# A change to a kernel

A Trainium2 kernel in raw Bass. Each change is traced through the code before it is run; then its result is given, and at the end why.

## The inputs

The reference program's inputs, by name, type and shape:

~~~text
x: float32 [8, 128, 128]
ctx_768: float32 [8, 128, 96]
mask_BxS_bf1: bool [8, 128]
mask_BxS2_bf1: bool [8, 128]
mask_BxS2_bk0: bool [8, 128]
L0_attn_Wq: float32 [128, 1024]
L0_attn_Wk: float32 [128, 1024]
L0_attn_Wv: float32 [128, 1024]
L0_attn_Wo: float32 [1024, 128]
L0_xattn_Wq: float32 [128, 512]
L0_xattn_Wk: float32 [96, 512]
L0_xattn_Wv: float32 [96, 512]
L0_xattn_Wout: float32 [512, 128]
L0_xattn_bout: float32 [128]
L0_ffn_router_w: float32 [8, 128]
L0_ffn_w1: float32 [8, 128, 512]
L0_ffn_b1: float32 [8, 512]
L0_ffn_w2: float32 [8, 512, 128]
L0_ffn_b2: float32 [8, 128]
L1_attn_Wq: float32 [16, 128, 64]
L1_attn_Wk: float32 [16, 128, 64]
L1_attn_Wv: float32 [16, 128, 64]
L1_attn_proj_w: float32 [128, 1024]
L1_attn_proj_b: float32 [128]
L1_xattn_Wq: float32 [128, 128]
L1_xattn_Wk: float32 [96, 128]
L1_xattn_Wv: float32 [96, 128]
L1_xattn_W_film_in: float32 [128, 256]
L1_xattn_b_film_in: float32 [256]
L1_xattn_W_film_out: float32 [128, 256]
L1_xattn_b_film_out: float32 [256]
L1_xattn_g_norm_in: float32 [128]
L1_xattn_b_norm_in: float32 [128]
L1_xattn_g_norm_out: float32 [128]
L1_xattn_b_norm_out: float32 [128]
L1_xattn_g_ffn: float32 [128]
L1_xattn_b_ffn: float32 [128]
L1_xattn_W1: float32 [128, 512]
L1_xattn_b1: float32 [512]
L1_xattn_W2: float32 [512, 128]
L1_xattn_b2: float32 [128]
L1_xattn_log_dt: float32 [128]
L1_xattn_A_re: float32 [128, 64]
L1_xattn_A_im: float32 [128, 64]
L1_xattn_C_re: float32 [128, 64]
L1_xattn_C_im: float32 [128, 64]
L1_xattn_D_skip: float32 [128]
L1_xattn_mod_gate: float32 []
L1_ffn_wqkv: float32 [2, 128, 1536]
L1_ffn_q_scale: float32 [2, 64]
L1_ffn_k_scale: float32 [2, 64]
L1_ffn_wo: float32 [2, 512, 128]
L1_ffn_ln_g: float32 [2, 128]
L1_ffn_ln_b: float32 [2, 128]
L1_ffn_w1: float32 [2, 128, 682]
L1_ffn_b1: float32 [2, 682]
L1_ffn_w2: float32 [2, 341, 128]
L1_ffn_b2: float32 [2, 128]
L2_attn_Wq: float32 [128, 128]
L2_attn_bq: float32 [128]
L2_attn_Wk: float32 [128, 128]
L2_attn_bk: float32 [128]
L2_attn_Wv: float32 [128, 128]
L2_attn_bv: float32 [128]
L2_attn_Wo: float32 [128, 128]
L2_attn_bo: float32 [128]
L2_attn_rel_k_emb: float32 [257, 8]
L2_attn_rel_v_emb: float32 [257, 8]
L2_xattn_Wq: float32 [128, 128]
L2_xattn_Wk: float32 [96, 128]
L2_xattn_Wv: float32 [96, 128]
L2_xattn_Wo: float32 [128, 128]
L2_ffn_gate_w: float32 [128, 8]
L2_ffn_w1: float32 [8, 128, 512]
L2_ffn_w2: float32 [8, 512, 128]
L3_attn_Wq_down: float32 [128, 1024]
L3_attn_Wk_down: float32 [128, 1024]
L3_attn_Wv_down: float32 [128, 1024]
L3_attn_Wq_up_c: float32 [64, 4]
L3_attn_Wq_up_e: float32 [64, 4]
L3_attn_Wk_up_c: float32 [64, 4]
L3_attn_Wk_up_e: float32 [64, 4]
L3_attn_Wv_up: float32 [64, 8]
L3_attn_Wc: float32 [128, 128]
L3_xattn_ln_x_g: float32 [96]
L3_xattn_ln_x_b: float32 [96]
L3_xattn_ln_l_g: float32 [128]
L3_xattn_ln_l_b: float32 [128]
L3_xattn_qn_g: float32 [64]
L3_xattn_kn_g: float32 [64]
L3_xattn_Wq: float32 [128, 128]
L3_xattn_Wkv: float32 [256, 96]
L3_xattn_Wlkv: float32 [256, 128]
L3_xattn_Wo: float32 [128, 128]
L3_xattn_bo: float32 [128]
L3_ffn_w_g: float32 [128, 8]
L3_ffn_c_fc: float32 [8, 128, 512]
L3_ffn_c_proj: float32 [8, 512, 128]
~~~

## The kernel

This version passes the check below. Parts that the changes do not touch are left out, as marked.

~~~python
import itertools
from contextlib import ExitStack
import numpy as np
import concourse.bass as bass
from concourse import mybir
LAYERS = (0, 1, 2, 3, 4, 5, 6, 7, 8, 9, 10, 11)
ALU = mybir.AluOpType
ACT = mybir.ActivationFunctionType
F32 = mybir.dt.float32
BF16 = mybir.dt.bfloat16
AX_X = mybir.AxisListType.X
ds = bass.ds
P = 128
# ... lines 14 to 47 left out
class Core:
# ... lines 49 to 67 left out
    def take_masks(self, dve):
        dve.wait_ge(self.inputs_loaded, 64)
        self.nc.vector.tensor_copy(self.text_on[:, :], self.text_bytes[:, :])
        self.nc.vector.tensor_scalar(self.key_bias[:, :], self.mask_bytes[:, 0:B * P], 1.0, FAR, ALU.subtract, ALU.mult)
# ... lines 72 to 77 stand in the diff
        m = Marks(self.ln_sem[engine], names, self.ln_passed[engine])
        self.ln_passed[engine] += len(m.names)
# ... lines 80 to 93 left out
def for_heads(bias, n=4):
    return bias.unsqueeze(1).broadcast_to([bias.shape[0], n, bias.shape[1]])
def layer_l0_xattn(core, tag, w):
    nc, ps, norm = core.nc, core.ps, NormInBlock(core)
    H, K = 8, 64
    CH = H * K // P
    S_BANKS, T_BANKS, F_BANKS, O_BANKS = (0, 1), (2, 3), (4, 5), (6, 7)
# ... lines 101 to 112 left out
        core.count(n) for n in (
            "ones_set", "x_out", "x_biased", "bank_filled", "bank_emptied", "attn_scores", "attn_tops", "attn_shifted",
            "attn_turned", "attn_exped", "attn_valued", "attn_inverse", "attn_normed", "attn_added"))
# ... lines 116 to 126 left out
    with nc.Block(tag, no_gpsimd_drain=True) as block:
        @block.gpsimd
        def _(pool):
# ... lines 130 to 133 left out
            for h in range(2):
                pool.wait_ge(norm.xn.sem, norm.batch(norm.xn, B // 2 * (h + 1) - 1))
                xs = core.x[:, B // 2 * h:B // 2 * (h + 1), :]
                nc.gpsimd.tensor_tensor(xs, xs, bo.unsqueeze(1).broadcast_to([P, B // 2, D]), ALU.add) \
# ... lines 138 to 140 left out
        def _(pe):
# ... lines 142 to 163 left out
            for fill in first:
                if fill == ("v", 0):
                    norm.pe(pe, 0, O_BANKS[0])
# ... lines 167 to 169 left out
            norm.pe(pe, 1, O_BANKS[1])
            for n in TURNS:
                if 0 <= n < B:
                    for par in range(2):
# ... lines 174 to 176 left out
                        for i in range(CH):
                            t = nc.tensor.transpose(ps[T_BANKS[par]][:, i * P:(i + 1) * P],
                                                    shift[:, par, i * P:(i + 1) * P], core.ident[:, :])
# ... lines 180 to 221 left out
        def _(act):
# ... lines 223 to 237 left out
            for fill in first:
                if fill == ("q", 0, 0):
                    act.wait_ge(norm.turned.sem, norm.half(norm.turned, 0))
                    nc.scalar.copy(core.xnT[:, half(0)], ps[O_BANKS[0]][:, :]).then_inc(x_out.sem, x_out.up())
# ... lines 242 to 253 left out
        def _(dve):
# ... lines 255 to 257 left out
            nc.vector.tensor_copy(core.xnT[:, half(1)], ps[O_BANKS[1]][:, :]).then_inc(x_out.sem, x_out.up())
# ... lines 259 to 296 left out
class NormInBlock:
    EVENTS = ("stats", "aggr", "eps", "rstd", "xn", "turned")
    def __init__(self, core, src=None, out=None, earlier=None):
        self.core, self.nc = core, core.nc
# ... lines 301 to 310 left out
        nc, core, half = self.nc, self.core, B // 2
# ... lines 312 to 321 left out
        core, half = self.core, B // 2
# ... lines 323 to 333 left out
        core, half = self.core, B // 2
# ... lines 335 to 338 left out
    def pe(self, pe, h, bank):
        for b in range(B // 2 * h, B // 2 * (h + 1)):
            pe.wait_ge(self.xn.sem, self.batch(self.xn, b))
            t = self.nc.tensor.transpose(self.core.ps[bank][:, b % 4 * P:(b % 4 + 1) * P], self.out[:, b, :],
                                         self.core.ident[:, :])
        t.then_inc(self.turned.sem, self.turned.up())
class SmallHeads:
# ... lines 346 to 348 left out
    def __init__(self, core, c, wo, more=None, o=None):
        self.core, self.nc, self.wo = core, core.nc, wo
# ... lines 351 to 382 left out
    def pe_masks(self, pe, p, bias):
        for n in (2 * p, 2 * p + 1):
            on, mask = bias(p // 2, n % 4)
            self.nc.tensor.matmul(self.by_head(self.core.ps[n % 4][:, :]), on, mask, start=True, stop=False)
    def pe_turn(self, pe, p):
        for n in (2 * p, 2 * p + 1):
# ... lines 389 to 391 left out
            for i in range(4):
                t = self.nc.tensor.transpose(self.core.ps[4 + n % 2][:, i * P:(i + 1) * P],
                                             self.shift[:, n % 4, i * P:(i + 1) * P], self.core.ident[:, :])
# ... lines 395 to 407 left out
    def pe_back(self, pe, b, bank):
        for j in range(4):
            t = self.nc.tensor.transpose(self.core.ps[bank][:, j * P:(j + 1) * P],
                                         self.oT[:, j * P:(j + 1) * P], self.core.ident[:, :])
        t.then_inc(self.back.sem, self.back.up())
    def pe_turn_out(self, pe, b, bank):
        self.nc.tensor.transpose(self.core.ps[bank][:, 0:P], self.o_of(b).rearrange("p h d -> p (h d)"),
                                 self.core.ident[:, :]).then_inc(self.turned_out.sem, self.turned_out.up())
    def pe_project(self, pe, b, bank):
# ... lines 417 to 424 stand in the diff
                pe.wait_ge(self.normed.sem, self.normed.at((p - 4) // 2))
                self.pe_turn_out(pe, (p - 4) // 2, 7)
            if p + 2 < self.STEPS:
                before_scores(p + 2)
                self.pe_free(pe, p + 2)
                self.pe_masks(pe, p + 2, bias)
                self.pe_products(pe, p + 2, False, True)
            if p % 2 and 0 <= (p - 3) // 2 < B:
                b = (p - 3) // 2
                pe.wait_ge(self.outs.sem, self.outs.at(b))
                if b > 0:
                    pe.wait_ge(self.added.sem, self.added.at(b - 1))
                self.pe_back(pe, b, 7)
            if 1 <= p <= self.STEPS:
                self.pe_values(pe, p - 1)
            if p % 2 == 0 and 0 <= (p - 4) // 2 < B:
                self.pe_project(pe, (p - 4) // 2, 7)
# ... lines 442 to 446 left out
    def dve_shift(self, dve, p):
        for n in (2 * p, 2 * p + 1):
            dve.wait_ge(self.tops.sem, self.tops.at(n))
            self.nc.vector.tensor_tensor(self.by_head(self.shift[:, n % 4, :]), self.by_head(self.core.ps[n % 4][:, :]),
                                         self.top[:, n % 4, :].unsqueeze(2).broadcast_to([P, 4, P]), ALU.add) \
                .then_inc(self.shifted.sem, self.shifted.up())
    def dve_norm(self, dve, b, bank):
# ... lines 454 to 457 left out
        self.nc.vector.tensor_tensor(self.o_of(b), o[:, :, 0:8],
                                     self.inv[:, b % 2, :].unsqueeze(2).broadcast_to([P, 16, 8]), ALU.mult) \
# ... lines 460 to 496 left out
def layer_l2_xattn(core, tag, w):
    nc, ps, norm = core.nc, core.ps, NormInBlock(core)
# ... lines 499 to 503 left out
        core.count(n) for n in ("ones_set", "keys_made", "values_made", "keys_out", "keys_read",
                                                "keys_out1", "values_out", "x_out", "queries_made", "queries_out"))
    half = lambda h: slice(h * BANK, h * BANK + BANK)
    made = lambda bank: ps[bank][:, :].rearrange("p (b h d) -> p b h d", b=4, h=16)
    with nc.Block(tag, no_gpsimd_drain=True) as block:
# ... lines 509 to 518 left out
        def _(pe):
# ... lines 520 to 534 left out
            def before_scores(p):
# ... lines 536 to 539 left out
                    pe.wait_ge(values_out.sem, values_out.at(1))
                if p == 8:
                    pe.wait_ge(keys_out1.sem, keys_out1.at(3))
# ... lines 543 to 549 stand in the diff
            act.wait_ge(*core.w_loaded[tag])
            act.wait_ge(keys_made.sem, keys_made.at(0))
            for i in range(4):
# ... lines 553 to 576 left out
def layer_l3_attn(core, tag, w):
    nc, ps, norm = core.nc, core.ps, NormInBlock(core)
# ... lines 579 to 586 left out
    (ones_set, eff_made, eff_out, x_out, made, rotated, k_summed, q_summed, keys_out, values_made, values_out) = (
        core.count(n) for n in ("ones_set", "eff_made", "eff_out", "x_out", "made", "rotated",
                                                "k_summed", "q_summed", "keys_out", "values_made", "values_out"))
    half = lambda h: slice(h * BANK, h * BANK + BANK)
    ORDER = (("k", eff_k[:, 0, :]), ("ks", eff_k[:, 1, :]), ("q", eff_q[:, 0, :]), ("qs", eff_q[:, 1, :]))
    with nc.Block(tag, no_gpsimd_drain=True) as block:
# ... lines 593 to 605 left out
        def _(pe):
# ... lines 607 to 633 left out
            def before_scores(p):
# ... lines 635 to 637 left out
                    pe.wait_ge(rotated.sem, rotated.at(3))
                if p in (0, 8):
# ... lines 640 to 646 stand in the diff
            act.wait_ge(*core.w_loaded[tag])
            for n, eff in enumerate((eff_q, eff_k)):
# ... lines 649 to 668 left out
        def _(dve):
# ... lines 670 to 673 left out
            def rotate(h):
                for n, (name, table) in enumerate((("k", cos), ("ks", sin), ("q", cos), ("qs", sin))):
                    dve.wait_ge(made.sem, made.at(4 * h + n))
                    nc.vector.tensor_tensor(rope[name][:, half(h)].rearrange("p (b t) -> p b t", t=P),
                                            ps[4 * h + n][:, :].rearrange("p (b t) -> p b t", t=P),
                                            table.unsqueeze(1).broadcast_to([P, 4, P]), ALU.mult) \
# ... lines 680 to 696 left out
        self.core, self.nc, self.tag = core, core.nc, tag
# ... lines 698 to 700 left out
        self.picks, self.before = [c.take(B, 8) for _ in range(2)], [c.take(B, 8) for _ in range(2)]
# ... lines 702 to 708 left out
    def pe(self, pe):
        for b in range(B):
            mm = self.nc.tensor.matmul(self.scores()[:, b * 8:(b + 1) * 8], self.core.xnT[:, b * P:(b + 1) * P], self.wr,
                                       start=True, stop=True)
        mm.then_inc(self.scored.sem, self.scored.up())
# ... lines 714 to 825 left out
def mixture(core, tag, c, w1, w2, act_func, route, aside=None):
    nc, ps, x, norm = core.nc, core.ps, core.x, NormInBlock(core)
# ... lines 828 to 830 left out
    UP_BANKS, Y_BANKS = (0, 1, 2, 3), (4, 5, 6)
# ... lines 832 to 837 left out
    with nc.Block(tag, no_gpsimd_drain=True) as block:
# ... lines 839 to 855 left out
        def _(pe):
            def up(u):
# ... lines 858 to 860 left out
                for i in range(HC):
                    if u > 0:
                        pe.wait_ge(up_out.sem, up_out.at((u - 1) * HC + i))
                    nc.tensor.matmul(ps[UP_BANKS[i]][:, :], wa[e % 2][:, i * P:(i + 1) * P], core.xnT[:, half(h)],
                                     start=True, stop=True).then_inc(up_made.sem, up_made.up())
            def down(u):
# ... lines 867 to 870 left out
                for t in range(4):
                    for i in range(HC):
# ... lines 873 to 878 stand in the diff
            pe.wait_ge(x_out.sem, x_out.at(1))
            route.pe(pe)
            for u in range(UNITS + 1):
                if u < UNITS:
                    up(u)
                if u == COUNTS_AT:
# ... lines 885 to 890 stand in the diff
            act.wait_ge(norm.turned.sem, norm.half(norm.turned, 0))
            nc.scalar.copy(core.xnT[:, half(0)], ps[Y_BANKS[0]][:, :]).then_inc(x_out.sem, x_out.up())
            route.act(act)
            core.load_table(act_func)
            for u in range(UNITS):
                if u >= 2:
                    act.wait_ge(down_made.sem, down_made.at(u - 2))
                for i in range(HC):
                    act.wait_ge(up_made.sem, up_made.at(u * HC + i))
                    nc.scalar.activation(hT[u % 2][:, i, :], ps[UP_BANKS[i]][:, :], act_func) \
# ... lines 901 to 927 left out
def over_experts(col):
    return col.unsqueeze(2).broadcast_to([P, B, 8])
# ... lines 930 to 955 left out
def layer_l3_ffn(core, tag, w, w1, w2):
    nc, ps, x, norm = core.nc, core.ps, core.x, NormInBlock(core)
# ... lines 958 to 965 left out
    UP_BANKS, Y_BANKS = (0, 1, 2, 3), (4, 5, 6)
# ... lines 967 to 970 left out
    made, back = [c.take(3, D) for _ in range(FIRST, LAST)], c.take(2 * B, D)
# ... lines 972 to 982 left out
    with nc.Block(tag, no_gpsimd_drain=True) as block:
# ... lines 984 to 1030 left out
        def _(pe):
            def up(j):
# ... lines 1033 to 1035 left out
                for i in range(HC):
                    if j > 0:
                        pe.wait_ge(up_out.sem, up_out.at((j - 1) * HC + i))
                    nc.tensor.matmul(ps[UP_BANKS[i]][:, 0:N(j)], wa[:, e, i * P:(i + 1) * P], tokens,
# ... lines 1040 to 1051 left out
            def turn(g):
# ... lines 1053 to 1057 left out
                else:
                    pe.wait_ge(emptied.sem, emptied.at(0))
# ... lines 1060 to 1065 stand in the diff
            pe.wait_ge(x_out.sem, x_out.at(1))
            route.pe(pe)
            for j in range(A):
# ... lines 1069 to 1086 left out
        def _(act):
# ... lines 1088 to 1097 left out
            for j in range(len(jobs)):
# ... lines 1099 to 1105 left out
                for i in range(HC):
                    act.wait_ge(up_made.sem, up_made.at(j * HC + i))
                    nc.scalar.activation(hT[j % 2][:, i, 0:N(j)], ps[UP_BANKS[i]][:, 0:N(j)], ACT.Gelu) \
# ... lines 1109 to 1166 left out
def layer_l0_ffn(core, tag, w, w1, w2):
    nc, ps, norm = core.nc, core.ps, NormInBlock(core)
# ... lines 1169 to 1182 left out
    UP_BANKS, DOWN_BANKS, TURN_BANK, OUT_BANKS = (0, 1, 2), (3, 4), 5, (6, 7)
# ... lines 1184 to 1187 left out
        core.count(n) for n in (
            "route_chain", "route_logits", "route_shifted", "route_exp", "route_by_token", "route_by_expert",
            "route_chosen", "route_gates", "route_picks", "route_counts", "x_out", "rows_loaded", "attn_tops",
            "attn_shifted", "attn_scores", "qk_out", "attn_projected", "attn_exped", "attn_valued", "attn_outs",
            "bank_filled", "bank_emptied", "attn_turned", "attn_added"))
# ... lines 1193 to 1196 left out
    with nc.Block(tag, no_gpsimd_drain=True) as block:
# ... lines 1198 to 1206 left out
        def _(pool):
            for h in range(2):
                norm.pool(pool, h)
            pool.wait_ge(weighed.sem, weighed.at(3))
# ... lines 1211 to 1223 stand in the diff
            nc.tensor.matmul(ps[3][:, 0:64], tri, flat(mask), start=True, stop=True).then_inc(counted.sem, counted.up())
            for b in range(B):
# ... lines 1226 to 1229 left out
                nc.tensor.matmul(ps[UP_BANKS[b % 3]][:, 0:E * CAP], core.xn[:, b, :],
# ... lines 1231 to 1235 left out
            def turn(task):
# ... lines 1237 to 1245 left out
                for i in range(4):
                    src = (scored if kind == "given" else yT)[:, 4 * h + i, first:last, :].rearrange("p e c -> p (e c)")
                    t = nc.tensor.transpose(ps[TURN_BANK][0:CAP * (last - first), i * P:(i + 1) * P], src,
                                            core.ident[:, :])
                t.then_inc(filled.sem, filled.up())
            for e in range(E + 3):
                if e < E:
                    for i in range(HC):
# ... lines 1254 to 1256 left out
                        nc.tensor.matmul(ps[UP_BANKS[m % 3]][:, 0:N], wa[:, e, i * P:(i + 1) * P],
# ... lines 1258 to 1281 left out
        def _(act):
# ... lines 1283 to 1288 left out
            for b in range(B):
                act.wait_ge(gathered.sem, gathered.at(b))
                nc.scalar.copy(taken[:, :, b, :], ps[UP_BANKS[b % 3]][:, 0:E * CAP].rearrange("p (e c) -> p e c", e=E)) \
                    .then_inc(copied.sem, copied.up())
            for e in range(E):
                if e >= 2:
                    act.wait_ge(down.sem, down.at(e - 2))
                for i in range(HC):
                    m = HC * e + i
                    act.wait_ge(up.sem, up.at(m))
                    nc.scalar.activation(hT[e % 2][:, i, :], ps[UP_BANKS[m % 3]][:, 0:N], ACT.Gelu,
                                         bias=b1[:, e, i:i + 1]).then_inc(gelu.sem, gelu.up())
        @block.vector
        def _(dve):
# ... lines 1303 to 1323 left out
            spread_out = lambda a, n: flat(a)[:, by_two(n)].unsqueeze(2).broadcast_to([P, 2 * E, CAP])
# ... lines 1325 to 1356 left out
def layer_l0_attn(core, tag, w):
    nc, ps, norm = core.nc, core.ps, NormInBlock(core)
# ... lines 1359 to 1361 left out
    both = c.take(2 * CH, D)
    ek, ekT, us, gg, mm = c.take(CH, P), c.take(CH * P), c.take(CH * P), c.take(CH, D), c.take(D)
    top, tot, inv = c.take(2, CH), c.take(2, CH), c.take(2, CH)
    K_BANKS, T_BANKS, U_BANKS, G_BANKS = (0, 1), (2, 3), (4, 5), (6, 7)
# ... lines 1366 to 1370 left out
        core.count(n) for n in (
            "x_out", "keys_out1", "keys_out", "keys_made", "attn_tops", "attn_exped", "attn_turned", "qk_out",
            "exped_left", "queries_made", "queries_out", "attn_shifted", "attn_scores", "attn_inverse", "attn_normed",
            "attn_valued", "attn_outs", "attn_projected", "attn_added"))
    with nc.Block(tag, no_gpsimd_drain=True) as block:
# ... lines 1376 to 1451 left out
        def _(act):
            def exps(b):
                for n in range(2):
                    act.wait_ge(tops.sem, tops.at(2 * b + n))
                    for i in range(4):
                        j = 4 * n + i
                        e = nc.scalar.activation(ek[:, j, :], ps[K_BANKS[n]][:, i * P:(i + 1) * P], ACT.Exp,
                                                 bias=top[:, b % 2, j:j + 1], accum_out=tot[:, b % 2, j:j + 1])
# ... lines 1460 to 1481 left out
        def _(dve):
# ... lines 1483 to 1493 left out
            for s in range(B + 2):
# ... lines 1495 to 1506 left out
                if 0 <= s - 1 < B:
                    dve.wait_ge(inverse.sem, inverse.at(s - 1))
                    for n in range(2):
                        dve.wait_ge(heads_made.sem, heads_made.at(2 * (s - 1) + n))
                        nc.vector.tensor_tensor(gg[:, chunks(n), :], by_chunk(ps[G_BANKS[n]][:, :]),
                                                inv[:, (s - 1) % 2, chunks(n)].unsqueeze(2).broadcast_to([P, 4, P]),
# ... lines 1513 to 1519 left out
def layer_l1_attn(core, tag, w):
    nc, ps, norm = core.nc, core.ps, NormInBlock(core)
    H, K, UNITS, STEPS = 16, 64, B // 2, 2 * B
    S_BANKS, T_BANKS, F_BANKS, O_BANKS = (0, 1), (2, 3), (4, 5), (6, 7)
# ... lines 1524 to 1539 left out
        core.count(n) for n in (
            "ones_set", "x_out", "bank_filled", "bank_emptied", "v_stored", "v_loaded0", "v_loaded1",
            "attn_scores", "attn_tops", "attn_shifted", "attn_turned", "attn_exped", "attn_valued", "attn_inverse",
            "attn_normed", "attn_added"))
# ... lines 1544 to 1556 left out
    with nc.Block(tag, no_gpsimd_drain=True) as block:
# ... lines 1558 to 1583 left out
        def _(pe):
# ... lines 1585 to 1590 left out
            def project(u, m):
# ... lines 1592 to 1596 left out
                else:
                    weight, first = (wq, 4 * (m - 4)) if m < 8 else (wk, 4 * (m - 8))
                    for i in range(4):
                        for n in range(2):
                            t = nc.tensor.matmul(
                                tokens(out[rows(n), i * P:(i + 1) * P]), weight[:, (first + i) * K:(first + i + 1) * K],
# ... lines 1603 to 1608 stand in the diff
                if 0 <= n < STEPS:
                    for i in range(2):
# ... lines 1611 to 1613 left out
                        for j in range(4):
                            t = nc.tensor.transpose(ps[T_BANKS[i]][:, j * P:(j + 1) * P],
                                                    shift[:, i, j * P:(j + 1) * P], core.ident[:, :])
# ... lines 1617 to 1643 left out
                if n == -5:
                    norm.pe(pe, 1, O_BANKS[1])
                if 0 <= n < STEPS:
# ... lines 1647 to 1651 left out
                    for i in range(2):
# ... lines 1653 to 1655 left out
                        for j in range(4):
                            t = nc.tensor.matmul(ps[O_BANKS[i]][:, j * (K + 1):(j + 1) * (K + 1)], prob[:, 4 * i + j, :],
                                                 vaug[:, b % 4, 8 * i + n % 2 * 4 + j, :], start=True, stop=True)
                        t.then_inc(valued.sem, valued.up())
                if 0 <= n - 1 < STEPS:
                    pe.wait_ge(normed.sem, normed.at(2 * (n - 1) + 1))
                    out = bank()
                    for j in range(4):
                        t = nc.tensor.transpose(out[:, j * P:(j + 1) * P], o[:, (n - 1) % 2, j, :], core.ident[:, :])
                    t.then_inc(filled.sem, filled.up())
                if finished(n) is not None:
                    pe.wait_ge(emptied.sem, emptied.at(place["yT", finished(n), 1]))
                    out = bank()
                    for i in range(2):
                        t = nc.tensor.transpose(out[:, i * P:(i + 1) * P], yT[:, i, :], core.ident[:, :])
                    t.then_inc(filled.sem, filled.up())
        @block.scalar
        def _(act):
# ... lines 1674 to 1694 left out
            nc.scalar.copy(core.xnT[:, half(0)], ps[O_BANKS[0]][:, :]).then_inc(x_out.sem, x_out.up())
            for n in TURNS:
# ... lines 1697 to 1701 left out
                if finished(n) is not None:
                    for i in range(2):
                        nc.scalar.activation(yT[:, :, rows(i)], tokens(bank()[:, 0:P]), ACT.Identity, bias=bp) \
# ... lines 1705 to 1718 left out
        def _(dve):
# ... lines 1720 to 1722 left out
            nc.vector.tensor_copy(core.xnT[:, half(1)], ps[O_BANKS[1]][:, :]).then_inc(x_out.sem, x_out.up())
# ... lines 1724 to 1749 left out
        super().__init__(core, out=out)
        self.first, self.chained = core.count("norm_first"), core.count("chained")
    def pool(self, pool, h):
        core, tt, rows = self.core, self.nc.gpsimd.tensor_tensor, slice(B // 2 * h, B // 2 * (h + 1))
# ... lines 1754 to 1763 left out
def layer_l3_xattn(core, tag, w):
    nc, ps = core.nc, core.ps
# ... lines 1766 to 1791 left out
        core.count(n) for n in (
            "ones_set", "qk_turned", "keys_out1", "keys_made", "values_made", "values_out", "squared", "reduced",
            "summed", "rooted", "united", "turned_half", "keys_out", "x_out", "x_biased", "qk_made", "made_squared",
            "made_reduced", "made_clamped", "made_rooted", "added_half", "keys_read", "queries_out", "queries_made",
            "qk_out", "attn_scores", "attn_tops", "attn_shifted", "attn_turned", "attn_exped", "attn_valued",
            "attn_inverse", "attn_normed", "attn_turned_out", "attn_outT", "attn_projected", "attn_added"))
    TURNS = range(-2, STEPS + 1)
    with nc.Block(tag, no_gpsimd_drain=True) as block:
        @block.gpsimd
        def _(pool):
# ... lines 1802 to 1809 left out
            for s in range(STEPS):
                pool.wait_ge(made_clamped.sem, made_clamped.at(s))
                nc.gpsimd.tensor_tensor(rn2, ss2, power[:, 0:8], ALU.pow).then_inc(made_rooted.sem, made_rooted.up())
                if s < 2:
                    pool.wait_ge(norm.xn.sem, norm.batch(norm.xn, B - 1))
                    xs = core.x[:, in_half(s), :]
                    nc.gpsimd.tensor_tensor(xs, xs, bo.unsqueeze(1).broadcast_to([P, B // 2, D]), ALU.add) \
                        .then_inc(biased.sem, biased.up())
        @block.tensor
        def _(pe):
            for n in range(2):
                for b in range(B // 2 * n, B // 2 * (n + 1)):
                    t = nc.tensor.transpose(ps[n][0:CTX, b % 4 * P:(b % 4 + 1) * P], core.ctxk[:, b, :], core.ident[:, :])
# ... lines 1823 to 1844 left out
            def make_values(s):
                if s > 0:
                    pe.wait_ge(queries_out.sem, queries_out.at(2 * (s - 1) + 1))
                for b in range(2 * s, 2 * s + 2):
                    t = nc.tensor.matmul(ps[5][:, b % 2 * P:(b % 2 + 1) * P], latT[:, b * P:(b + 1) * P], wvl,
# ... lines 1850 to 1855 stand in the diff
                    if s > 0:
                        pe.wait_ge(shifted.sem, shifted.at(2 * (s - 1) + 1))
# ... lines 1858 to 1866 left out
                if 0 <= s + 1 < STEPS:
                    pe.wait_ge(made_normed.sem, made_normed.at(s + 1))
                    pe.wait_ge(lat_values_out.sem, lat_values_out.at(s + 1))
                    for i in range(4):
                        t = nc.tensor.transpose(ps[5][:, i * P:(i + 1) * P], qk[:, i, :], core.ident[:, :])
# ... lines 1872 to 1874 left out
                if s == -1:
                    pe.wait_ge(keys_normed.sem, keys_normed.at(1))
                    for n in range(2):
                        for b in range(B // 2 * n, B // 2 * (n + 1)):
                            t = nc.tensor.transpose(ps[n][:, b % 4 * P:(b % 4 + 1) * P], normed_keys[:, b, :], core.ident[:, :])
                        t.then_inc(keys_turned.sem, keys_turned.up())
                if 0 <= s - 1 < STEPS:
# ... lines 1882 to 1884 left out
                    for i in range(2):
                        t = nc.tensor.transpose(ps[7][:, i * P:(i + 1) * P], o[:, i, :], core.ident[:, :])
                    t.then_inc(turned_out.sem, turned_out.up())
                if 0 <= s < STEPS:
                    for h in range(H):
# ... lines 1890 to 1894 left out
                        for i in range(4):
                            t = nc.tensor.transpose(ps[2 + h][:, i * P:(i + 1) * P], shift[:, h, i * P:(i + 1) * P],
                                                    core.ident[:, :])
# ... lines 1898 to 1918 left out
        def _(act):
            core.load_table(ACT.Exp)
            act.wait_ge(*core.w_loaded[tag])
            for n in range(2):
                act.wait_ge(context_turned.sem, context_turned.at(n))
                nc.scalar.activation(cnT[0:CTX, half(n)], ps[n][0:CTX, :], ACT.Identity, bias=bx[0:CTX], scale=gx[0:CTX]) \
# ... lines 1925 to 1934 left out
            for h in range(2):
                act.wait_ge(norm.turned.sem, norm.half(norm.turned, h))
                nc.scalar.activation(latT[:, half(h)], ps[6 + h][:, :], ACT.Identity, bias=bl, scale=gl) \
# ... lines 1938 to 1973 left out
        def _(dve):
# ... lines 1975 to 1984 left out
            def spread(rn):
                return rn.unsqueeze(2).broadcast_to([P, 8, K])
            for s in TURNS:
                if 0 <= s - 1 < STEPS:
# ... lines 1989 to 1992 left out
                    nc.vector.tensor_tensor(by_head(flat(o)), out[:, :, 0:K], inv.unsqueeze(2).broadcast_to([P, 4, K]),
# ... lines 1994 to 2000 left out
                if 0 <= s < STEPS:
# ... lines 2002 to 2005 left out
                    for h in range(H):
                        dve.wait_ge(tops.sem, tops.at(2 * s + h))
                        nc.vector.tensor_tensor(by_key(shift[:, h, :]), by_key(ps[h][:, :]),
                                                top[:, h, :].unsqueeze(2).broadcast_to([P, 2, 2 * P]), ALU.add) \
# ... lines 2010 to 2033 left out
def layer_l2_attn(core, tag, w):
    nc, ps, norm = core.nc, core.ps, NormInBlock(core)
# ... lines 2036 to 2060 left out
        core.count(n) for n in ("ones_set", "x_out", "queries_made", "keys_made", "values_made", "masked_out",
                                "queries_out", "keys_read", "keys_out", "values_out", "rel_made", "rel_out_act",
                                "rel_out_dve", "x_biased", "relv_made", "relv_act", "relv_dve", "relv_back",
                                "relv_inverse", "relv_normed", "relv_summed"))
    half = lambda h: slice(h * BANK, h * BANK + BANK)
    with nc.Block(tag, no_gpsimd_drain=True) as block:
        @block.gpsimd
        def _(pool):
# ... lines 2069 to 2080 left out
            nc.gpsimd.tensor_tensor(core.x[:, :, :], core.x[:, :, :], bo.unsqueeze(1).broadcast_to([P, B, D]),
# ... lines 2082 to 2084 left out
                nc.gpsimd.tensor_tensor(sm.o_of(b), sm.o_of(b), part[:, b % 2, :, :], ALU.add) \
                    .then_inc(relv_summed.sem, relv_summed.up())
# ... lines 2087 to 2092 stand in the diff
                pe.wait_ge(x_out.sem, x_out.at(h))
                nc.tensor.matmul(ps[4 + h][:, :], wq, core.xnT[:, half(h)], start=True, stop=True) \
# ... lines 2095 to 2121 left out
            def relative(p):
                for n in (2 * p, 2 * p + 1):
                    for i in range(4):
                        s = nc.tensor.matmul(ps[n % 4][:, i * P:(i + 1) * P], sm.prob_of(n)[:, i, :],
                                             core.ident[:, :], start=False, stop=(i == 3))
# ... lines 2127 to 2159 left out
            for step in range(B + 2):
                if step < B:
# ... lines 2162 to 2164 left out
                    for j in range(4):
                        t = nc.tensor.transpose(ps[step][:, j * P:(j + 1) * P], oR[:, step, j, :], core.ident[:, :])
# ... lines 2167 to 2173 left out
        def _(act):
# ... lines 2175 to 2179 left out
            for i in range(4):
                nc.scalar.activation(qm[:, i, half(0)], ps[4][:, :], ACT.Identity, scale=of_four[:, i:i + 1],
                                     bias=bq[:, i:i + 1]).then_inc(masked_out.sem, masked_out.up())
            nc.scalar.activation(sm.qT[:, half(0)], ps[4][:, :], ACT.Identity, bias=bq1) \
                .then_inc(queries_out.sem, queries_out.up())
            for h in range(2):
                act.wait_ge(keys_made.sem, keys_made.at(h))
                nc.scalar.activation(keys[:, half(h)], ps[6 + h][:, :], ACT.Identity, bias=bk[:, 0:1]) \
# ... lines 2188 to 2273 left out
def layer_l1_ffn(core, tag, w):
    nc, ps = core.nc, core.ps
# ... lines 2276 to 2278 left out
    A_BANKS, T_BANKS, QK_BANKS, O_BANKS = (0, 1), (2, 3), (4, 5), (6, 7)
# ... lines 2280 to 2282 left out
    X_BANK = ((6, 7), (4, 6))
    c = Carve(core.scratch)
    res, xn2, xn2T, moved = c.take(B, D), c.take(2, D), c.take(B * P), c.take(2, HF)
    sq, unit_, turned, cosed, rotated = (c.take(2, BANK) for _ in range(5))
# ... lines 2287 to 2310 left out
        core.count(n) for n in (
            "ones_set", "x_biased", "x_turned", "keys_out1", "x_out", "qk_made", "squared", "values_made", "values_out",
            "reduced", "summed", "rooted", "united", "turned_half", "added_half", "qk_turned", "qk_out", "attn_scores",
            "attn_tops", "attn_shifted", "attn_turned", "attn_exped", "attn_valued", "attn_inverse", "attn_normed",
            "attn_turned_out", "attn_outT", "attn_projected", "attn_added", "made_turned", "keys_out", "shift_dve",
            "made_reduced", "made_clamped", "made_rooted", "made_normed", "gated_up", "gated_gelu", "gated_gate",
# ... lines 2317 to 2319 left out
    with nc.Block(tag, no_gpsimd_drain=True) as block:
# ... lines 2321 to 2376 left out
        def _(pe):
            def turn_x(d, h):
# ... lines 2379 to 2382 left out
                else:
                    pe.wait_ge(joined.sem, joined.at(2 * (d - 1) + h))
                    pe.wait_ge(taken.sem, taken.at(hand_at(d, -1)))
                    for b in range(B // 2 * h, B // 2 * (h + 1)):
                        t = nc.tensor.transpose(ps[bank][:, b % 4 * P:(b % 4 + 1) * P], res[:, b, :], core.ident[:, :])
# ... lines 2388 to 2403 left out
            def turn_qk(g):
                for n in range(2):
# ... lines 2406 to 2408 left out
                    for i in range(4):
                        t = nc.tensor.transpose(ps[T_BANKS[n]][:, i * P:(i + 1) * P], rotated[:, n, i * P:(i + 1) * P],
                                                core.ident[:, :])
# ... lines 2412 to 2430 left out
            def turn_out(g):
                pe.wait_ge(normed.sem, normed.at(2 * g + 1))
                for i in range(4):
                    t = nc.tensor.transpose(ps[O_BANKS[0]][:, i * P:(i + 1) * P],
                                            o.rearrange("p h k -> p (h k)")[:, i * P:(i + 1) * P], core.ident[:, :])
                t.then_inc(turned_out.sem, turned_out.up())
            def turn_shifted(g):
                for n in range(2):
                    pe.wait_ge(shifted.sem, shifted.at(2 * g + n))
                    for i in range(4):
                        t = nc.tensor.transpose(ps[T_BANKS[n]][:, i * P:(i + 1) * P], shift[:, n, i * P:(i + 1) * P],
                                                core.ident[:, :])
                    t.then_inc(turned_s.sem, turned_s.up())
            def project_out(d, g):
# ... lines 2445 to 2447 left out
                for i in range(4):
                    m = nc.tensor.matmul(ps[O_BANKS[1]][:, Y_AT:Y_AT + D], oT[:, i, :], wo[d][:, i, :],
                                         start=(i == 0), stop=(i == 3))
                m.then_inc(projected.sem, projected.up())
            def hand(d, n, bank):
# ... lines 2453 to 2455 left out
                if n > 0:
                    pe.wait_ge(xn_made.sem, xn_made.at(2 * (g - 1) + 1))
                    t = nc.tensor.transpose(ps[bank][:, HF:HF + P], xn2[:, (g - 1) % 2, :], core.ident[:, :])
# ... lines 2459 to 2462 left out
            def value(g):
# ... lines 2464 to 2467 left out
                for n in range(2):
                    pe.wait_ge(exped.sem, exped.at(2 * g + n))
                    for i in range(4):
                        m = nc.tensor.matmul(ps[O_BANKS[n]][:, i * (K + 1):(i + 1) * (K + 1)], prob[:, n, i, :],
# ... lines 2472 to 2483 left out
            def down(d, h):
                pe.wait_ge(gated.sem, gated.at(chunk_at(d, h, CHUNKS - 1)))
                for t in range(4):
                    for i, m in enumerate(WIDTHS):
# ... lines 2488 to 2493 stand in the diff
            for d in range(DEPTH):
                if d == 0:
# ... lines 2496 to 2545 left out
        def _(act):
            def low(d, h):
                turned_x = norm.half(norm.turned, h) if d == 0 else x_turned.at(2 * (d - 1) + h)
                act.wait_ge(norm.turned.sem if d == 0 else x_turned.sem, turned_x)
                nc.scalar.copy(core.xnT[0:HF, half(h)], ps[X_BANK[d][h]][0:HF, :]).then_inc(x_low.sem, x_low.up())
# ... lines 2551 to 2559 left out
            def copy_out(g):
                act.wait_ge(turned_out.sem, turned_out.at(g))
                nc.scalar.copy(oT.rearrange("p i t -> p (i t)"), ps[O_BANKS[0]][:, :]).then_inc(outT.sem, outT.up())
            def take(d, n, bank):
                act.wait_ge(handed.sem, handed.at(hand_at(d, n)))
                if n > 0:
                    a = nc.scalar.activation(xn2T[:, (n - 1) * P:n * P], ps[bank][:, HF:HF + P], ACT.Identity,
                                             bias=lb[d], scale=lg[d])
# ... lines 2568 to 2570 left out
            def scale(g):
# ... lines 2572 to 2576 left out
                for part, src in ((0, res[:, g % 8, 0:HF]), (HF, moved[:, g % 2, :])):
                    nc.scalar.activation(xn2[:, g % 2, part:part + HF], src, ACT.Identity, bias=offset, scale=rstd) \
                        .then_inc(xn_made.sem, xn_made.up())
            def gelu(d, h, i):
# ... lines 2581 to 2584 left out
                nc.scalar.activation(gl[0:m, n % 2, :], ps[GATED_BANKS[h][i][1]][0:m, :], ACT.Gelu, bias=bg[d][0:m, i:i + 1]) \
# ... lines 2586 to 2643 left out
        def _(dve):
            def high(d, h):
# ... lines 2646 to 2648 left out
                nc.vector.tensor_copy(by_token(core.xnT[HF:P, half(h)])[:, :, 1:P],
                                      by_token(ps[X_BANK[d][h]][HF:P, :])[:, :, 0:P - 1]).then_inc(x_high.sem, x_high.up())
# ... lines 2651 to 2805 left out
    N, R, S = SSM, TAPS, SEGMENTS
# ... lines 2807 to 2870 left out
def top_attention(core, tag, c, spare, toe, wq, wk, wv, film, film_bias, gate, g_in, b_in, u, scale_out, shift_out):
    nc, ps, norm = core.nc, core.ps, NormInBlock(core)
# ... lines 2873 to 2895 left out
    with nc.Block(tag, no_gpsimd_drain=True) as block:
# ... lines 2897 to 3005 left out
        def _(act):
# ... lines 3007 to 3023 left out
            for t in TURNS:
                if 0 <= t - 1 < B:
# ... lines 3026 to 3029 left out
                    for h in range(H):
                        a = nc.scalar.activation(e_left[:, h, :], left[:, b % 2 * H + h, :], ACT.Exp,
                                                 bias=nmax[:, b % 2, h:h + 1], accum_out=tot_left[:, b % 2, h:h + 1])
                    a.then_inc(exped_left.sem, exped_left.up())
                if 0 <= t < B:
# ... lines 3035 to 3037 left out
                    for h in range(H):
                        a = nc.scalar.activation(e[:, h, :], s[:, t % 2 * H + h, :], ACT.Exp,
                                                 bias=nmax[:, t % 2, h:h + 1], accum_out=tot[:, t % 2, h:h + 1])
                    a.then_inc(exped.sem, exped.up())
                if 0 <= t - 2 < B:
# ... lines 3043 to 3047 left out
                    for n, out in enumerate((film_in[:, 0, :], scale_out[:, b, :])):
                        nc.scalar.activation(out, bank[:, n * P:(n + 1) * P], ACT.Identity, scale=gate,
                                             bias=core.ones[:, 0:1]).then_inc(film_out.sem, film_out.up())
# ... lines 3051 to 3328 left out
def build(nc, x_in, ctx_in, ctxk_in, masks_in, text_in, ssm_in, out, weights, experts):
    names = [LAYER_NAMES[n] for n in LAYERS]
    with ExitStack() as ctx:
# ... lines 3332 to 3377 left out
        with nc.Block("start", no_gpsimd_drain=True) as block:
            @block.sync
            def _(sp):
# ... lines 3381 to 3391 left out
                sp.dma_start(core.taken_dram[0:n * P, :].rearrange("(t p) d -> p t d", p=P),
                             core.zeros[:, :].unsqueeze(1).broadcast_to([P, n, D])).then_inc(core.taken_cleared, 16)
# ... lines 3394 to 3400 left out
            def _(pool):
# ... lines 3402 to 3419 left out
                nc.gpsimd.memset(core.ident[:, :], 0.0).then_inc(prepared, 1)
# ... lines 3421 to 3470 left out
~~~

## The check

Each version is built for the chip and then run in the instruction-level simulator with its race detector on. The run must end, and the outputs must be finite and agree with the reference within bounds. A version can fail by a data race, a semaphore race, a deadlock, NaN or inf, wrong values, a read of memory that it has not written, or a refusal by the build. The simulator fills memory that was never written with NaN and refuses most reads of bytes that still belong to an earlier tile.

## Change 1, to the kernel above

~~~diff
--- before.py
+++ after.py
@@ -72,6 +72,11 @@
         self.nc.vector.tensor_scalar(self.lat_key_bias[:, :, 0:P],
                                      self.mask_bytes[:, B * P:].rearrange("p (b k) -> p b k", b=B), 1.0, FAR,
                                      ALU.subtract, ALU.mult)
+    def keep_clock(self, bank, n):
+        out = self.ps[bank][:, :].rearrange("p (n k) -> p n k", k=P)
+        for _ in range(n):
+            self.nc.tensor.matmul(out, self.ident[:, :], self.ident[:, :].unsqueeze(1).broadcast_to([P, 4, P]),
+                                  start=True, stop=True)
     def load_table(self, func):
         self.nc.scalar.activation(self.unused[:, :], self.ones[:, 0:1], func)
     def ln_marks(self, engine, names):
@@ -417,8 +422,10 @@
         pe.wait_ge(self.outT.sem, self.outT.at(b))
         self.nc.tensor.matmul(self.core.ps[bank][:, P:P + D], self.o2[:, b % 2, :], self.wo, start=True, stop=True) \
             .then_inc(self.projected.sem, self.projected.up())
-    def pe(self, pe, bias, before_scores):
+    def pe(self, pe, bias, before_scores, first_wait):
         for p in range(-2, self.STEPS + 3):
+            if p == 0:
+                self.core.keep_clock(*first_wait)
             if 0 <= p < self.STEPS:
                 self.pe_turn(pe, p)
             if p % 2 == 0 and 0 <= (p - 4) // 2 < B:
@@ -543,7 +550,7 @@
                     pe.wait_ge(queries_out.sem, queries_out.at(1))
             sm.pe(pe, lambda b, j: (core.ones_bf[32 * j:32 * j + 1, :],
                                     core.key_bias[32 * j:32 * j + 1, b * P:(b + 1) * P].unsqueeze(1)
-                                    .broadcast_to([1, 4, P])), before_scores)
+                                    .broadcast_to([1, 4, P])), before_scores, (6, 1))
         @block.scalar
         def _(act):
             core.load_table(ACT.Exp)
@@ -640,7 +647,7 @@
                     pe.wait_ge(q_summed.sem, q_summed.at(p // 8))
                     pe.wait_ge(keys_out.sem, keys_out.at(p // 2 + 3))
             sm.pe(pe, lambda b, j: (core.ident_bf[:, :], core.causal_bf[:, :].unsqueeze(1).broadcast_to([P, 4, P])),
-                  before_scores)
+                  before_scores, (4, 2))
         @block.scalar
         def _(act):
             core.load_table(ACT.Exp)
@@ -873,6 +880,7 @@
                         mm = nc.tensor.matmul(ps[Y_BANKS[u % 3]][:, t * P:(t + 1) * P], hT[h][:, i, t * P:(t + 1) * P],
                                               wb[e % 2][:, i, :], start=(i == 0), stop=(i == HC - 1))
                 mm.then_inc(down_made.sem, down_made.up())
+            core.keep_clock(UP_BANKS[0], 3)
             for h in range(2):
                 norm.pe(pe, h, Y_BANKS[h])
             pe.wait_ge(*core.w_loaded[tag])
@@ -885,6 +893,7 @@
                     route.pe_counts(pe)
                 if u > 0:
                     down(u - 1)
+            core.keep_clock(UP_BANKS[0], 1)
         @block.scalar
         def _(act):
             core.load_table(ACT.Exp)
@@ -1060,6 +1069,7 @@
                 for t in range(groups[g].start, groups[g].stop):
                     m = nc.tensor.transpose(ps[TURN_BANKS[g]][:, t % 4 * P:(t % 4 + 1) * P], taken[:, t, :], core.ident[:, :])
                 m.then_inc(filled.sem, filled.up())
+            core.keep_clock(UP_BANKS[0], 2)
             for h in range(2):
                 norm.pe(pe, h, Y_BANKS[h])
             pe.wait_ge(*core.w_loaded[tag])
@@ -1211,13 +1221,16 @@
             conv_kernels(core, pool, 2)
         @block.tensor
         def _(pe):
+            core.keep_clock(0, 3)
             for h in range(2):
                 norm.pe(pe, h, OUT_BANKS[h])
             for h in range(2):
                 pe.wait_ge(x_out.sem, x_out.at(h))
             pe_logits(core, pe, tag, wr, logits_done)
+            core.keep_clock(2, 1)
             pe.wait_ge(ready.sem, ready.at(0))
             nc.tensor.transpose(ps[1][0:64, 0:P], flat(prob), core.ident[:, :]).then_inc(turned.sem, turned.up())
+            core.keep_clock(2, 2)
             pe.wait_ge(chosen.sem, chosen.at(0))
             nc.tensor.transpose(ps[2][:, 0:64], left, core.ident[0:64, 0:64]).then_inc(back.sem, back.up())
             pe.wait_ge(masked.sem, masked.at(0))
@@ -1603,6 +1616,7 @@
                                 tokens(core.xnT[:, 2 * u * P:2 * u * P + 2 * P])[:, :, rows(n)], start=True, stop=True)
                 t.then_inc(filled.sem, filled.up())
             pe.wait_ge(*core.w_loaded[tag])
+            core.keep_clock(O_BANKS[0], 2)
             norm.pe(pe, 0, O_BANKS[0])
             pe.wait_ge(x_out.sem, x_out.at(0))
             for n in TURNS:
@@ -1850,6 +1864,8 @@
                                          start=True, stop=True)
                 t.then_inc(lat_values.sem, lat_values.up())
             for s in TURNS:
+                if s == 0:
+                    core.keep_clock(7, 3)
                 if 0 <= s < STEPS:
                     pe.wait_ge(queries_out.sem, queries_out.at(2 * s + 1))
                     pe.wait_ge(keys_out.sem, keys_out.at(1))
@@ -2087,6 +2103,7 @@
         @block.tensor
         def _(pe):
             pe.wait_ge(*core.w_loaded[tag])
+            core.keep_clock(2, 3)
             for h in range(2):
                 norm.pe(pe, h, h)
             for h in range(2):
@@ -2488,6 +2505,7 @@
                         mm = nc.tensor.matmul(ps[DOWN_BANK[h]][:, t * P:(t + 1) * P], hT[h][0:m, i, t * P:(t + 1) * P],
                                               w2[d][0:m, i, :], start=(i == 0), stop=(i == CHUNKS - 1))
                 mm.then_inc(down_made.sem, down_made.up())
+            core.keep_clock(X_BANK[0][0], 2)
             for h in range(2):
                 turn_x(0, h)
             pe.wait_ge(*core.w_loaded[tag])
~~~

### Trace

**Step 1. Hunks in order.**
- `Core.keep_clock(bank, n)`: n matmuls of `ident` by `ident` broadcast to [P,4,P], writing all 512 columns of `ps[bank]`. No wait and no increment.
- `SmallHeads.pe` gains `first_wait` and calls `keep_clock(*first_wait)` at `p == 0`.
- `layer_l2_xattn` passes (6, 1); `layer_l3_attn` passes (4, 2).
- `mixture`: bank 0 three times at the start of the PE stream, once at its end.
- `layer_l3_ffn`: bank 0 twice before `norm.pe`.
- `layer_l0_ffn`: bank 0 three times first, bank 2 once after the logits, bank 2 twice after the transpose of `prob`.
- `layer_l1_attn`: bank 6 twice before `norm.pe`.
- `layer_l3_xattn`: bank 7 three times at `s == 0`.
- `layer_l2_attn`: bank 2 three times first.
- `layer_l1_ffn`: bank 6 twice before `turn_x`.

**Step 2. Is the matmul legal?** The stationary operand is [128,128]. The moving operand is [128,4,128], which is 512 columns. The output is [128,4,128], 512 fp32, exactly one 2 KiB bank. The Trainium skill's PSUM page allows one bank per matmul, so this fits. Both operands come from `ident`, so their dtypes agree whatever that dtype is. A broadcast moving operand of the same shape already occurs in `core.causal_bf[:, :].unsqueeze(1).broadcast_to([P, 4, P])`. `ident` is filled in the "start" block and read by every later transpose. `self.ps` is the list used as `core.ps`. Nothing to refuse.

**Step 3. Can `start=True` destroy an open accumulation?** It clears the bits of its whole bank. In `SmallHeads`, groups held open by `pe_masks` (`stop=False`) lie in `n % 4`, banks 0 to 3. The extra matmuls go to 4 or 6. In `mixture` and `layer_l3_ffn` the start calls precede any group. No open group shares a target bank in the printed lines.

**Step 4. Signature of `pe`.** `first_wait` has no default. Two callers are printed and both supply it. `layer_l2_attn` has its own `relative(p)` and the helpers take a `bank` argument, which points to its own loop; its lines 2127 to 2159 are left out.

**Step 5. `layer_l2_xattn`, bank 6.** Trips p = -2 and -1 run `before_scores(0)`, `before_scores(1)`, masks and products into banks 0 to 3. Then p = 0 writes bank 6, before `pe_turn(0)` writes banks 4 and 5. Is an earlier reader of bank 6 still running? `before_scores` has `pe.wait_ge(values_out.sem, values_out.at(1))` under a condition that is left out, and delays `keys_out1.at(3)` and `queries_out.at(1)` to p = 8. The projection banks are left out. So neither a conflict nor full safety can be read off here.

**Step 6. `layer_l3_attn`, bank 4.** `rotate(h)` reads `ps[4 * h + n]`, so h = 1, n = 0 reads bank 4 on DVE and increments `rotated` a fifth time, which is `rotated.at(4)`. PE reaches p = 0 having run `before_scores(0)` and (1). Printed waits: `rotated.at(3)`, `q_summed.at(0)`, `keys_out.at(3)`. These concern half 0. The first old write of bank 4, `pe_turn(0)`, follows work derived from `shifted`, which DVE issues in its own queue; the new matmul is ahead of that. Is there any other edge from the half-1 rotation? It could come from the value projection, or from the order of the sums on their engine. Lines 593 to 605 and 607 to 633 are left out and hold both. If values go to banks released by half 1, PE has already waited for `rotated.at(4)` or later. If they go to banks 0 and 1, no printed wait covers bank 4, and the write would conflict with the DVE read. This stays an open risk. The differing choices, 6 in one layer and 4 in the other, are consistent with each bank being picked by who last read it.

**Step 7. `mixture`.** Start: bank 0, next written by `up(0)` in PE order, which the TensorE page states for matmuls (they start and complete in program order). Prior readers belong to the previous block. The end of a `Block` is not printed, but the existing `up(0)` writes bank 0 at u = 0 with no wait of its own on that earlier block. End call: the last write of bank 0 is `up(UNITS-1)`, read by ACT into `hT`. `down(UNITS-1)`, run at u = UNITS, reads that `hT`; its waits at 867 to 870 are left out, but it must come after the activation that produces its operand. PE then issues the extra matmul after the reader. That closes it.

**Step 8. `layer_l3_ffn`, `layer_l1_attn`, `layer_l2_attn`, `layer_l1_ffn`.** Bank 0 comes before `up`. Bank 6 is rewritten by `norm.pe(pe, 0, O_BANKS[0])` or by `turn_x(0, 0)` on `X_BANK[0][0]` = 6, whose readers wait for `norm.turned`, incremented by a later transpose on PE. Bank 2 in `layer_l2_attn` precedes `norm.pe(pe, h, h)` into 0 and 1; later bank-2 users are fed by PE. No reader within these blocks can be ahead.

**Step 9. `layer_l0_ffn`.** Bank 0 thrice, before everything. After `pe_logits`, bank 2 once, then `ps[1]`, then bank 2 twice, then wait `chosen.at(0)` and the transpose into `ps[2][:, 0:64]`. Bank 2's first reader follows `back`, incremented by that transpose, after all three extra matmuls. `norm.pe` uses 6 and 7. The bank used by `pe_logits` is left out; a logits bank of 2 would collide, though nothing printed suggests it.

**Step 10. `layer_l3_xattn`, bank 7.** ACT reads `ps[6 + h]` into `latT`, so bank 7 for h = 1. At s = -1 PE waits `made_normed.at(0)` and `lat_values_out.at(0)`. Queries and values for step 0 need only half 0 of `latT`, so is the h = 1 read done? ACT issues both `latT` activations before its loop work, and its queue is strict FIFO, so any later ACT result in the chain implies the bank-7 read. The bank's next printed write is the `turned_out` transpose at s = 1, after the added matmuls. Closed as far as that chain runs through ACT.

**Step 11. Weighing.** No semaphore is added, so counts and deadlock are unchanged. No needed result is overwritten in the printed lines once readers are ordered. The riskiest new access is bank 4 in `layer_l3_attn`, for which the closing line would lie among the left-out ones; the nearest printed support is `keys_out.at(3)` with `q_summed.at(0)`. If the version fails, it should be a PSUM race there or on bank 6 of `layer_l2_xattn`. With no fault certain from the printed code, the forecast is a pass with moderate confidence.

Verdict before the run: it passes the check (chance of passing: 62 in 100).

### Result

The version failed with a data race.

~~~text
PsumBankConflict: PSUM bank conflict (core 0): DVE READ(bank4) and the earlier PE WRITE(bank4) both use PSUM bank 4, partitions 0-31, and nothing orders them: the earlier instruction is PE instruction #4819 and engine DVE is only synchronized with PE instructions through #4813.
Prior Instruction I-12290 :  PE Matmult out=[dt.float32@bank4_set:[[512, 128], [1, 512]]] in=[dt.float32@ident_set:[[128, 128], [0, 4], [1, 128]], dt.float32@ident_set:[[128, 128], [1, 128]]] start_tensor_calc=True stop_tensor_calc=True tile_size=(128, 128) tile_position=(0, 0) 
Current Instruction I-12993 : DVE TensorTensor wait:S[made]>=5 out=[dt.float32@scratch_set+12592:[[25088, 128], [1, 512]]] in=[dt.float32@bank4_set:[[512, 128], [1, 512]], dt.float32@weights1_set+3280:[[7680, 128], [0, 4], [1, 128]]] op=AluOpType.mult  update:S[rotated]++1
~~~

## Trying a fix

Step 6 found it: `keep_clock` (PE #4819) rewrites bank 4 while DVE, waiting `made` >= 5 and synchronized only through #4813, still has to read it for the fifth `rotated`. PE needs `rotated.at(4)` just before the added matmuls; earlier could hold back scores.

~~~diff
--- before.py
+++ after.py
@@ -426,5 +426,8 @@
         for p in range(-2, self.STEPS + 3):
             if p == 0:
-                self.core.keep_clock(*first_wait)
+                bank, n, *emptied = first_wait
+                for sem, count in emptied:
+                    pe.wait_ge(sem, count)
+                self.core.keep_clock(bank, n)
             if 0 <= p < self.STEPS:
                 self.pe_turn(pe, p)
@@ -648,5 +651,5 @@
                     pe.wait_ge(keys_out.sem, keys_out.at(p // 2 + 3))
             sm.pe(pe, lambda b, j: (core.ident_bf[:, :], core.causal_bf[:, :].unsqueeze(1).broadcast_to([P, 4, P])),
-                  before_scores, (4, 2))
+                  before_scores, (4, 2, (rotated.sem, rotated.at(4))))
         @block.scalar
         def _(act):
~~~

The fifth `rotated` increment comes from the instruction that reads bank 4, so the wait orders that read before both added matmuls. It stands directly before `pe_turn(0)`, which already had to follow the same read to reuse the bank, so a deadlock is unlikely. The wait adds no increment. Bank 6 in `layer_l2_xattn` and other added writes may still hide a second conflict; a pass is likelier. Chance of passing: 82 in 100.

The patched version passed the check.

The pass confirms that `rotated.at(4)` orders the bank-4 read and causes no deadlock in the simulator; the patched version was not run on a chip. The patch cures the fault and keeps both matmuls, giving up their freedom to start before that read ends. "earlier could hold back scores" and the forecast's claim about `pe_turn(0)` rest on left-out lines. The unchanged `(6, 1)` in `layer_l2_xattn` was not tested alone.

## Why change 1 failed

The deciding rule is the check's: two engines' accesses to one PSUM bank and quadrant need an order. The Trainium skill's PSUM page agrees. Before the change, the printed next writer of bank 4, `pe_turn(0)`, took `shift` from DVE; likely that dependency, with DVE's FIFO queue, kept it behind the rotation. A chip could be harmed: wrong keys if the write lands first, a `PSUM_COLLISION` if they overlap.

The trace in hindsight. Step 6 found the right pair and bank but left it open, then leaned on the differing choices of 6 and 4 as "consistent with each bank being picked by who last read it". That treats an author's choice as evidence of order. Step 11 went further and called `keys_out.at(3)` with `q_summed.at(0)` "the nearest printed support", although step 6 had already assigned them to half 0.

The printed code pointed to the failure: `4 * h + n` puts half 1 in banks 4 to 7, `rotated.at(3)` stops one increment short of bank 4's read, and the later forms of the printed waits come at `p == 8`. Step 6 also noted that the new matmul goes ahead of `pe_turn(0)`, hence ahead of the `shifted` dependency. It rightly asked for another edge and found none printed, yet step 11 still forecast a pass.

The second suspicion, bank 6 in `layer_l2_xattn`, stands unchanged in the patched version, which the simulator accepted.

To carry over. When a filler matmul with no wait is put into a PSUM bank, find that bank's last access by another engine and a wait that PE has already made that covers it, either on that access's own semaphore or through a chain of ordered work. A later writer protected by its data dependency does not protect a write inserted ahead of it.
